# A change to a kernel

A Trainium2 kernel in Tile for eight cores. Each change is traced through the code before it is run; then its result is given, and at the end why.

## The inputs

From the reference program:

~~~python
kernel_name = 'mk_seq_preln_d1_jaxref_r4_4bebd8'
~~~

The reference program's inputs, by name, type and shape, before any split over the cores:

~~~text
L0_attn_x: bfloat16 [4, 2048, 256]
L0_attn_Wq: bfloat16 [256, 128]
L0_attn_bq: bfloat16 [128]
L0_attn_Wk: bfloat16 [256, 128]
L0_attn_bk: bfloat16 [128]
L0_attn_Wv: bfloat16 [256, 128]
L0_attn_bv: bfloat16 [128]
L0_attn_Wa: bfloat16 [256, 1]
L0_attn_ba: bfloat16 [1]
L0_attn_Wb: bfloat16 [256, 1]
L0_attn_bb: bfloat16 [1]
L0_attn_Wg: bfloat16 [256, 128]
L0_attn_bg: bfloat16 [128]
L0_attn_Wo: bfloat16 [128, 256]
L0_attn_bo: bfloat16 [256]
L0_ffn_gamma_x: bfloat16 [256]
L0_ffn_gamma_slot: bfloat16 [256]
L0_ffn_slot_embeds: bfloat16 [8, 128, 256]
L0_ffn_w1: bfloat16 [256, 1024]
L0_ffn_w2: bfloat16 [1024, 256]
~~~

## The kernel

This version passes the check below. Parts that the changes do not touch are left out, as marked.

~~~python
import numpy as np
import ml_dtypes
import concourse.bass as bass
import concourse.tile as tile
from concourse import mybir
from concourse.libnrt import PhysicalAddress, get_dma_mask_from_physical, logical_to_physical_core_id
F32 = mybir.dt.float32
BF = mybir.dt.bfloat16
ACT = mybir.ActivationFunctionType
ALU = mybir.AluOpType
AX = mybir.AxisListType
PIECES = [[0], [1], [2], [3], [4], [5], [6], [7]]
RG = [list(range(8))]
HEAD = 78.0
ZMIN = 1e-33
CORES = ("core_a", "core_b", "hbm")
def input_shard_spec():
    return {
        "L0_attn_x": (("core_a", "core_b"), "hbm", None),
        "L0_ffn_slot_embeds": (CORES, None, None),
    }
def _constants():
    i = np.arange(128)
    ident = (i[:, None] == i[None, :]).astype(np.float32)
    ms = []
    for l in range(6):
        m = 1 << l
        bs, bt = i[:, None] // m, i[None, :] // m
        ms.append(-((bs % 2 == 0) & (bt == bs + 1)).astype(np.float32))
    return np.concatenate([ident] + ms, axis=1).astype(ml_dtypes.bfloat16)
def kernel(tc: tile.TileContext, ins: dict, outs: list) -> None:
    nc = tc.nc
    out = outs[0]
    P = 128
    NT = 8
    x = ins["L0_attn_x"]
    W = {k: ins["L0_attn_W" + k] for k in "qkvabgo"}
# ... lines 38 to 40 left out
    odd = nc.inline_tensor(
        np.tile((np.arange(8) % 2).astype(np.float32)[:, None], (1, 128)), name="oddcore"
    )
    with tc.sbuf_pool(name="sb", bufs=1) as sb:
        ps_cm = tc.psum_pool(name="ps", bufs=1)
        ps, n1, n2 = ps_cm.__enter__(), 4, 2
        def one():
            return ps.tile([P, 512], F32, name="one", tag="one", bufs=n1)
        def oneb():
            return ps.tile([P, 1024], BF, name="oneb", tag="one", bufs=n1)
        def two():
            return ps.tile([P, 1024], F32, name="two", tag="two", bufs=n2)
        def twob():
            return ps.tile([P, 2048], BF, name="twob", tag="two", bufs=n2)
        v4 = lambda p_: p_[:, 0:512].rearrange("p (j t) -> p j t", t=P)
        G = [slice(0, 4), slice(4, 8)]
        xs = sb.tile([P, NT, 256], BF, name="xs")
# ... lines 58 to 61 left out
        consts = sb.tile([P, 7, P], BF, name="consts")
        cr = cst[:, :].rearrange("p (l t) -> p l t", l=7)
        wq = sb.tile([P, 2, P], BF, name="wq")
        wg = sb.tile([P, 2, P], BF, name="wg")
        wkv = sb.tile([P, 2, 256], BF, name="wkv")
        wab = sb.tile([P, 2, 2], BF, name="wab")
        wo = sb.tile([P, 256], BF, name="wo")
        se = sb.tile([P, 256], BF, name="se")
        w1 = sb.tile([P, 2, 1024], BF, name="w1")
        w2 = sb.tile([P, 8, 256], BF, name="w2")
        bkv = sb.tile([1, 256], BF, name="bkv")
        bo = sb.tile([1, 256], BF, name="bo")
        bob = sb.tile([P, 256], BF, name="bob")
        bcb = sb.tile([P, 4], BF, name="bcb")
        gam = sb.tile([P, 2, 2], BF, name="gam")
        hodd = sb.tile([P, 1], F32, name="hodd")
        row = lambda h: h.rearrange("(a n) -> a n", a=1)
        wr = lambda k: W[k].rearrange("(k p) c -> p k c", p=P)
        nc.sync.dma_start(out=consts[:, 0, :], in_=cr[:, 0, :])
        nc.sync.dma_start(out=wab[:, :, 0:1], in_=wr("a"))
        nc.sync.dma_start(out=wkv[:, :, 0:128], in_=wr("k"))
        nc.scalar.dma_start(out=wab[:, :, 1:2], in_=wr("b"))
        nc.sync.dma_start(out=wkv[:, :, 128:256], in_=wr("v"))
        nc.gpsimd.dma_start(out=bcb[:, 2:3], in_=row(b_["a"]).to_broadcast([P, 1]))
        nc.gpsimd.dma_start(out=bkv[0:1, 0:128], in_=row(b_["k"]))
        nc.gpsimd.dma_start(out=bkv[0:1, 128:256], in_=row(b_["v"]))
        nc.gpsimd.dma_start(out=bcb[:, 3:4], in_=row(b_["b"]).to_broadcast([P, 1]))
        nc.gpsimd.dma_start(out=bcb[:, 0:1], in_=b_["q"].rearrange("(p n) -> p n", n=1))
        nc.gpsimd.dma_start(out=bcb[:, 1:2], in_=b_["g"].rearrange("(p n) -> p n", n=1))
        nc.sync.dma_start(out=wq[:], in_=wr("q"))
        nc.sync.dma_start(out=wg[:], in_=wr("g"))
        nc.sync.dma_start(out=se[:], in_=ins["L0_ffn_slot_embeds"].rearrange("a p d -> (a p) d"))
        nc.sync.dma_start(out=consts[:, 1:7, :], in_=cr[:, 1:7, :])
        nc.sync.dma_start(out=gam[:, 0, :], in_=ins["L0_ffn_gamma_x"].rearrange("(k p) -> p k", p=P))
# ... lines 96 to 100 left out
        nc.sync.dma_start(out=w2[:], in_=ins["L0_ffn_w2"].rearrange("(k p) h -> p k h", p=P))
        ident = consts[:, 0, :]
        at_cm = tc.sbuf_pool(name="at", bufs=1)
        at = at_cm.__enter__()
        ones = sb.tile([1, P], BF, name="ones")
        nc.vector.memset(ones[:], 1.0)
        mhalf = sb.tile([P, NT], F32, name="mhalf")
        nc.vector.memset(mhalf[:], -0.5)
        warm = sb.tile([P, 512], BF, name="warm")
        nc.vector.memset(warm[:], 0.0)
        def heat(n):
            pw = one()
            for _ in range(n):
                nc.tensor.matmul(pw[:], warm[:, 0:P], warm[:], start=True, stop=True)
        Xs = [None] + [at.tile([P, NT, P], BF, name=f"X{l}") for l in range(1, 7)]
        for l in range(1, 6):
            nc.vector.memset(Xs[l][:].bitcast(F32), 0.0)
        heat(22)
        pin = tc.keep_in_program_order
        order = tc.manual_schedule(engines={mybir.EngineType.DVE, mybir.EngineType.Activation, mybir.EngineType.Pool})
        order.__enter__()
        def rpow(o, i, c, op):
            nc.gpsimd.tensor_scalar(o, i, c, None, op)
            nc.gpsimd.tensor_tensor(o, o, mhalf[:, 0:o.shape[1]], ALU.pow)
        ia = at.tile([P, NT, P], BF, name="ia")
        nc.scalar.copy(out=ia[:], in_=ident.unsqueeze(1).to_broadcast([P, NT, P]))
        nc.scalar.preload_act_table_set("sigmoid_and_others")
        st = at.tile([P, NT, 6], F32, name="st1")
        mv = at.tile([P, NT, 2], F32, name="mv1")
        rstd = at.tile([P, NT], F32, name="rstd1")
        nmr = at.tile([P, NT], F32, name="nmr1")
        xn = at.tile([P, NT, 256], BF, name="xn")
        xnT = at.tile([P, 2, NT, P], BF, name="xnT")
        bc = sb.tile([P, 4], F32, name="bc")
        for g in range(2):
            sl = G[g]
            for j in range(4 * g, 4 * g + 4):
                nc.vector.bn_stats(out=st[:, j, :], in_=xs[:, j, :])
            for j in range(4 * g, 4 * g + 4):
                nc.vector.bn_aggr(out=mv[:, j, :], in_=st[:, j, :])
            rpow(rstd[:, sl], mv[:, sl, 1], 1e-5, ALU.add)
        ptx = [[None, None], [None, None]]
        def xnt(g, k):
            e = nc.vector.tensor_copy if k == 0 else nc.scalar.copy
            e(out=xnT[:, k, G[g], :], in_=v4(ptx[g][k]))
        for g in range(2):
            sl = G[g]
            nc.vector.scalar_tensor_tensor(nmr[:, sl], mv[:, sl, 0], -1.0, rstd[:, sl], ALU.mult, ALU.mult)
            for j in range(4 * g, 4 * g + 4):
                if j % 4 != 1:
                    if j == 7:
                        xnt(0, 0)
                    nc.vector.tensor_scalar(xn[:, j, :], xs[:, j, :], mv[:, j, 0:1], rstd[:, j:j + 1],
                                            ALU.subtract, ALU.mult)
                else:
                    nc.scalar.activation(xn[:, j, :], xs[:, j, :], ACT.Identity, bias=nmr[:, j:j + 1], scale=rstd[:, j:j + 1])
            for k in range(2):
                ptx[g][k] = oneb()
                for j in range(4 * g, 4 * g + 4):
                    nc.tensor.transpose(ptx[g][k][:, (j % 4) * P:(j % 4 + 1) * P], xn[:, j, k * P:(k + 1) * P], ident)
        xnt(0, 1)
        xnt(1, 0)
        xnt(1, 1)
        nc.vector.tensor_copy(out=bc[:], in_=bcb[:])
        qT = at.tile([P, NT, P], BF, name="qT")
        gT = at.tile([P, NT, P], BF, name="gT")
        arow = at.tile([P, NT, P], F32, name="arow")
        brw = at.tile([P, NT, P], BF, name="brw")
        bcol = at.tile([P, NT], F32, name="bcol")
        a0b = at.tile([1, NT], BF, name="a0b")
        D = at.tile([P, NT, P], BF, name="D")
        Db = at.tile([P, NT, P], BF, name="Db")
        kn = at.tile([P, NT, P], BF, name="kn")
        bv_bk = at.tile([P, NT, 256], BF, name="bvbk")
        kss = at.tile([P, NT], F32, name="kss")
        kri = at.tile([P, NT], F32, name="kri")
        kjunk = at.tile([P, P], BF, name="kjunk")
        qg = at.tile([P, NT, P], BF, name="qg")
        nbg = at.tile([P, NT], F32, name="nbg")
        gC = at.tile([P, NT], F32, name="gC")
        dcol = at.tile([P, NT], F32, name="dcol")
        dk = at.tile([P, NT, P], BF, name="dk")
        gI = at.tile([P, NT, P], BF, name="gI")
        knT = at.tile([P, NT, P], BF, name="knT")
        B = at.tile([P, NT, P], BF, name="B")
        Bl = [at.tile([P, NT, P], BF, name=f"B{l}") for l in range(6)]
        T = at.tile([P, NT, P], BF, name="T")
        R = at.tile([P, NT, P], BF, name="R")
        wm = at.tile([P, 2], F32, name="wm")
        sej = at.tile([P, 256], F32, name="sej")
        xsc = at.tile([P, NT, 256], BF, name="xsc")
        woc = at.tile([P, 256], BF, name="woc")
        seT = sb.tile([P, 2, P], BF, name="seT")
        ssq = at.tile([P, 2], F32, name="ssq")
        sen = at.tile([P, 256], BF, name="sen")
        gcol = at.tile([P, 2], F32, name="gcol")
        gxc = sb.tile([P, 2], F32, name="gxc")
        SL = at.tile([P, 2, 5, P], BF, name="SL")
        MN = at.tile([P, 2, 5, 2, P], BF, name="MN")
        bc4 = lambda c, sl: c[:, sl].unsqueeze(2).to_broadcast([P, 4, P])
        fl = lambda t: t.rearrange("p j t -> p (j t)")
        mk = lambda l: consts[:, 1 + l, :].unsqueeze(1).to_broadcast([P, 4, P])
        def proj(g, kind):
            pp = one()
            for k in range(2):
                if kind in "ab":
                    lhs = wab[:, k, "ab".index(kind):"ab".index(kind) + 1].to_broadcast([P, P])
                else:
                    lhs = (wq if kind == "q" else wg)[:, k, :]
                nc.tensor.matmul(pp[:], lhs, xnT[:, k, G[g], :], start=(k == 0), stop=(k == 1))
            return pp
        def alpha(g):
            sl = G[g]
            pa = proj(g, "a")
            nc.scalar.activation(arow[:, sl, :], v4(pa), ACT.Sigmoid, bias=bc[:, 2:3])
            nc.vector.tensor_copy(out=a0b[0:1, sl], in_=arow[0:1, sl, 0])
            nc.vector.memset(arow[:, sl, 0:1], 0.0)
            nc.vector.tensor_tensor_scan(fl(D[:, sl, :]), fl(arow[:, sl, :]), fl(ia[:, sl, :]), 0.0, ALU.mult, ALU.add)
        pkv = []
        def kv(g):
            pk = two()
            for j in range(4 * g, 4 * g + 4):
                o = pk[:, (j % 4) * 256:(j % 4 + 1) * 256]
                nc.tensor.matmul(o, ones[:], bkv[:], start=True, stop=False)
                for k in range(2):
                    nc.tensor.matmul(o, xnT[:, k, j, :], wkv[:, k, :], start=False, stop=(k == 1))
            pkv.append(pk[:].rearrange("p (j t) -> p j t", t=256))
        def norms(g):
            for j in range(4 * g, 4 * g + 4):
                nc.scalar.activation(kjunk[:], pkv[g][:, j % 4, 0:P], ACT.Square, accum_out=kss[:, j:j + 1])
            rpow(kri[:, G[g]], kss[:, G[g]], 1e-24, ALU.max)
        def keys(g):
            nc.vector.tensor_mul(kn[:, G[g], :], pkv[g][:, :, 0:P], bc4(kri, G[g]))
            pt = oneb()
            for j in range(4 * g, 4 * g + 4):
                nc.tensor.transpose(pt[:, (j % 4) * P:(j % 4 + 1) * P], kn[:, j, :], ident)
            return pt
        def keys_t(g, pt):
            nc.vector.tensor_copy(out=knT[:, G[g], :], in_=v4(pt))
            pb2 = one()
            for j in range(4 * g, 4 * g + 4):
                nc.tensor.matmul(pb2[:, (j % 4) * P:(j % 4 + 1) * P], knT[:, j, :], knT[:, j, :], start=True, stop=True)
            return pb2
        def beta(g):
            pb = proj(g, "b")
            nc.scalar.activation(brw[:, G[g], :], v4(pb), ACT.Sigmoid, bias=bc[:, 3:4])
        def gram(g, pb2):
            sl = G[g]
            nc.vector.tensor_mul(B[:, sl, :], v4(pb2), Db[:, sl, :])
            nc.vector.tensor_mul(Bl[0][:, sl, :], B[:, sl, :], mk(0))
            pt = one()
            nc.tensor.matmul(pt[:], ident, ia[:, sl, :], start=True, stop=False)
            for j in range(4 * g, 4 * g + 4):
                nc.tensor.matmul(pt[:, (j % 4) * P:(j % 4 + 1) * P], Bl[0][:, j, :], ident, start=False, stop=(j % 4 == 3))
            nc.vector.tensor_mul(Bl[1][:, sl, :], B[:, sl, :], mk(1))
            nc.vector.tensor_add(R[:, sl, :], ia[:, sl, :], Bl[0][:, sl, :])
            nc.gpsimd.tensor_mul(Bl[3][:, sl, :], B[:, sl, :], mk(3))
            return pt
        alpha(0)
        kv(0)
        alpha(1)
        kv(1)
        norms(0)
        norms(1)
        beta(0)
        beta(1)
        nc.vector.tensor_copy(out=dcol[:], in_=D[:, :, P - 1])
        t0 = keys(0)
        nc.vector.tensor_mul(Db[:, G[0], :], D[:, G[0], :], brw[:, G[0], :])
        p0 = keys_t(0, t0)
        t1 = keys(1)
        nc.vector.tensor_mul(Db[:, G[1], :], D[:, G[1], :], brw[:, G[1], :])
        pz = one()
        for j in range(NT):
            for k in range(2):
                nc.tensor.matmul(pz[:, j:j + 1], xnT[:, k, j, :], wab[:, k, 1:2], start=(k == 0), stop=(k == 1))
        nc.scalar.activation(bcol[:], pz[:, 0:NT], ACT.Sigmoid, bias=bc[:, 3:4])
        for j in range(NT):
            nc.scalar.activation(bv_bk[:, j, 0:P], pkv[j // 4][:, j % 4, P:256], ACT.Copy, scale=bcol[:, j:j + 1])
        nc.scalar.activation(sej[:], se[:], ACT.Square, accum_out=ssq[:, 0:1])
        pt0 = gram(0, p0)
        nc.scalar.copy(out=T[:, G[0], :], in_=v4(pt0))
        p1 = keys_t(1, t1)
        pt1 = gram(1, p1)
        for l in range(4, 6):
            for g in range(2):
                nc.gpsimd.tensor_mul(Bl[l][:, G[g], :], B[:, G[g], :], mk(l))
        rpow(ssq[:, 1:2], ssq[:, 0:1], 1e-24, ALU.max)
        for g in range(2):
            nc.gpsimd.tensor_mul(dk[:, G[g], :], kn[:, G[g], :], bc4(dcol, G[g]))
        for g in range(2):
            nc.vector.tensor_mul(Bl[2][:, G[g], :], B[:, G[g], :], mk(2))
        pg, pgv = [], []
        def gamma():
            pc = one()
            for j in range(NT):
                nc.tensor.matmul(pc[:, j:j + 1], D[0:1, j, :], a0b[0:1, j:j + 1], start=True, stop=True)
            nc.vector.scalar_tensor_tensor(nbg[:], pc[:, 0:NT], -1.0, bcol[:], ALU.mult, ALU.mult)
            pg.append(two())
            for j in range(NT):
                nc.tensor.matmul(pg[0][:, j * P:(j + 1) * P], a0b[0:1, j:j + 1].to_broadcast([1, P]), D[0:1, j, :], start=True, stop=True)
            pgv.append(pg[0][:].rearrange("p (j t) -> p j t", t=P))
            nc.vector.tensor_copy(out=gC[:], in_=pgv[0][:, :, P - 1])
        def bk(js):
            for j in js:
                nc.vector.tensor_scalar(bv_bk[:, j, P:256], kn[:, j, :], nbg[:, j:j + 1], None, ALU.mult)
        pqg = {}
        def qgate(kind, g):
            w, dst, f, c_ = (wq, qT, ACT.Identity, 0) if kind == "q" else (wg, gT, ACT.Sigmoid, 1)
            if g == 0:
                pqg[kind] = two()
                for h in range(2):
                    for k in range(2):
                        nc.tensor.matmul(pqg[kind][:, 512 * h:512 * h + 512], w[:, k, :], xnT[:, k, G[h], :], start=(k == 0), stop=(k == 1))
            nc.scalar.activation(dst[:, G[g], :], v4(pqg[kind][:, 512 * g:512 * g + 512]), f, bias=bc[:, c_:c_ + 1])
            if kind == "q":
                nc.vector.tensor_mul(qg[:, G[g], :], qT[:, G[g], :], pgv[0][:, G[g], :])
        def slot_embeds():
            nc.vector.tensor_scalar(sen[:], se[:], ssq[:, 1:2], None, ALU.mult)
            nc.vector.tensor_copy(out=gxc[:], in_=gam[:, 0, :])
            nc.vector.scalar_tensor_tensor(gcol[:], gam[:, 0, :], 16.0, gam[:, 1, :], ALU.mult, ALU.mult)
            pt = oneb()
            for k in range(2):
                nc.tensor.transpose(pt[:, k * P:(k + 1) * P], sen[:, k * P:(k + 1) * P], ident)
            for k in range(2):
                nc.vector.tensor_scalar(seT[:, k, :], pt[:, k * P:(k + 1) * P], gcol[:, k:k + 1], None, ALU.mult)
        def centre(which):
            src, dst = (wo, woc) if which == 0 else (bob, bob)
            nc.scalar.activation(sej[:], src[:], ACT.Copy, scale=-1.0 / 256, accum_out=wm[:, which:which + 1])
            nc.gpsimd.tensor_scalar(dst[:], src[:], wm[:, which:which + 1], None, ALU.add)
        def state_init():
            for g in range(2):
                nc.gpsimd.tensor_mul(gI[:, G[g], :], ia[:, G[g], :], bc4(gC, G[g]))
            nc.gpsimd.memset(SL[:, :, 0, :], 0.0)
            for h in range(2):
                nc.gpsimd.tensor_copy(out=MN[:, h, 0, :, :], in_=ia[:, 0:2, :])
            nc.gpsimd.dma_start(out=hodd[:], in_=odd[bass.ds(pid, 1), :].rearrange("a p -> p a"))
        side = {
            1: [gamma, lambda: bk(range(0, 4))],
            2: [state_init, lambda: bk(range(4, 8)), lambda: qgate("q", 0)],
            3: [lambda: qgate("q", 1), slot_embeds],
            4: [lambda: qgate("g", 0), lambda: centre(0)],
            5: [lambda: qgate("g", 1), lambda: centre(1)],
        }
        for l in range(1, 7):
            m = 1 << l
            X = Xs[l]
            def cols(t, j0, j1, par):
                v = t[:, j0:j1, :].rearrange("p j (n two m) -> p (j n) two m", two=2, m=m)
                return v[:, :, par, :]
            def pv(p_):
                return p_[:, 0:256].rearrange("p (n m) -> p n m", m=m)
            def pj(p_, j):
                n = 64 // m
                return pv(p_)[:, (j % 4) * n:(j % 4 + 1) * n, :]
            if l < 6:
                for g in range(2):
                    if l == 1 and g == 1:
                        nc.scalar.copy(out=T[:, G[1], :], in_=v4(pt1))
                    px = one()
                    for j in range(4 * g, 4 * g + 4):
                        nc.tensor.matmul(pj(px, j), Bl[l][:, j, :], cols(T, j, j + 1, 0), start=True, stop=True)
                    nc.scalar.copy(out=cols(X, 4 * g, 4 * g + 4, 0), in_=pv(px))
                for g in range(2):
                    js = range(4 * g, 4 * g + 4)
                    pr = one()
                    for j in js:
                        nc.tensor.matmul(pj(pr, j), X[:, j, :], cols(R, j, j + 1, 1), start=True, stop=True)
                    ptt = one()
                    nc.tensor.matmul(pv(ptt), ident, cols(T, 4 * g, 4 * g + 4, 0), start=True, stop=False)
                    for j in js:
                        nc.tensor.matmul(pj(ptt, j), R[:, j, :], cols(X, j, j + 1, 0), start=False, stop=(j % 4 == 3))
                    nc.scalar.copy(out=cols(T, 4 * g, 4 * g + 4, 0), in_=pv(ptt))
                    nc.vector.tensor_add(cols(R, 4 * g, 4 * g + 4, 1), cols(R, 4 * g, 4 * g + 4, 1), pv(pr))
                for f in side[l]:
                    f()
            else:
                H = slice(64, 128)
                for g in range(2):
                    px = one()
                    for j in range(4 * g, 4 * g + 4):
                        nc.tensor.matmul(px[H, (j % 4) * 64:(j % 4 + 1) * 64], B[0:64, j, H], T[0:64, j, 0:64], start=True, stop=True)
                    nc.scalar.activation(X[H, G[g], 0:64], px[H, 0:256].rearrange("p (j t) -> p j t", t=64), ACT.Copy, scale=-1.0)
                for g in range(2):
                    pr = one()
                    for j in range(4 * g, 4 * g + 4):
                        nc.tensor.matmul(pr[0:64, (j % 4) * 64:(j % 4 + 1) * 64], X[H, j, 0:64], R[H, j, H], start=True, stop=True)
                    nc.vector.tensor_copy(out=R[0:64, G[g], H], in_=pr[0:64, 0:256].rearrange("p (j t) -> p j t", t=64))
        order.__exit__(None, None, None)
        seTall = sb.tile([P, 8, 2, P], BF, name="seTall")
        with tc.collective(replica_groups=RG, shared_outs=[seTall[:]], sems=1) as cc:
            (r,) = cc.sems
            inc = cc.remote_dma_broadcast_einops(seTall[:], seT[:], remote_sem=r, repeat="R p k f -> S p R k f")
            cc.wait_inc(r, inc, acquire=[seTall[:]])
        uw = at.tile([P, NT, 256], BF, name="uw")
        nwT = at.tile([P, NT, P], BF, name="nwT")
        Pm = at.tile([P, NT, P], BF, name="Pm")
        for h in (0, 2, 1, 3):
            pu = one()
            for jj in range(2):
                j = 2 * h + jj
                nc.tensor.matmul(pu[:, jj * 256:(jj + 1) * 256], R[:, j, :], bv_bk[:, j, :], start=True, stop=True)
            e = nc.scalar.copy if h in (0, 1) else nc.vector.tensor_copy
            e(out=uw[:, 2 * h:2 * h + 2, :], in_=pu[:].rearrange("p (j t) -> p j t", t=256))
        for h in (0, 2, 1, 3):
            pp = one()
            s2 = slice(2 * h, 2 * h + 2)
            nc.tensor.matmul(pp[:, 0:256], ident, gI[:, s2, :], start=True, stop=False)
            for jj in range(2):
                j = 2 * h + jj
                nc.tensor.matmul(pp[:, jj * P:(jj + 1) * P], uw[:, j, P:256], dk[:, j, :], start=False, stop=(jj == 1))
            e = nc.vector.tensor_copy if h in (0, 1) else nc.scalar.copy
            e(out=Pm[:, s2, :], in_=pp[:, 0:256].rearrange("p (j t) -> p j t", t=P))
        Ssend = at.tile([P, P], BF, name="Ssend")
        for c in range(4):
            for h in range(2):
                j = 4 * h + c
                pz = one()
                if c < 3:
                    nc.tensor.matmul(pz[:, P:256], Pm[:, j, :], MN[:, h, c, 0, :], start=True, stop=True)
                nc.tensor.matmul(pz[:, 256:384], MN[:, h, c, 0, :], Pm[:, j, :], start=True, stop=True)
                if c < 3:
                    nc.scalar.copy(out=MN[:, h, c + 1, :, :], in_=pz[:, P:384].rearrange("p (a t) -> p a t", t=P))
                else:
                    nc.scalar.copy(out=MN[:, h, 4, 1, :], in_=pz[:, 256:384])
                ps_ = one()
                nc.tensor.matmul(ps_[:, 0:P], dk[:, j, :], uw[:, j, 0:P], start=True, stop=(c == 0))
                if c > 0:
                    nc.tensor.matmul(ps_[:, 0:P], Pm[:, j, :], SL[:, h, c, :], start=False, stop=not (c == 3 and h == 1))
                if c == 3 and h == 1:
                    nc.tensor.matmul(ps_[:, 0:P], MN[:, 1, 4, 1, :], SL[:, 0, 4, :], start=False, stop=True)
                    nc.vector.tensor_copy(out=Ssend[:], in_=ps_[:, 0:P])
                else:
                    nc.vector.tensor_copy(out=SL[:, h, c + 1, :], in_=ps_[:, 0:P])
        Sall = at.tile([P, 8, P], BF, name="Sall")
        sin = at.tile([P, P], BF, name="sin")
        S4 = at.tile([P, P], BF, name="S4")
        with tc.collective(replica_groups=RG, shared_outs=[Sall[:]], sems=1) as cc:
            (r,) = cc.sems
            inc = cc.remote_dma_broadcast_einops(Sall[:], Ssend[:], remote_sem=r, repeat="R p f -> S p R f")
            cc.wait_inc(r, inc, acquire=[Sall[:]])
        pw = two()
        for g in range(2):
            for j in range(4 * g, 4 * g + 4):
                nc.tensor.matmul(pw[:, j * P:(j + 1) * P], bv_bk[:, j, P:256], R[:, j, :], start=True, stop=True)
            e = nc.vector.tensor_copy if g == 0 else nc.scalar.copy
            e(out=nwT[:, G[g], :], in_=v4(pw[:, 512 * g:512 * g + 512]))
        V1 = at.tile([P, NT, P], BF, name="V1")
        S0 = at.tile([P, NT, P], BF, name="S0")
        UT = at.tile([P, NT, P], BF, name="UT")
        PT = at.tile([P, NT, P], BF, name="PT")
        oT = sb.tile([P, NT, P], BF, name="oT")
        pv1 = two()
        for g in range(2):
            for c in range(4):
                j = 4 * g + c
                nc.tensor.matmul(pv1[:, j * P:(j + 1) * P], MN[:, g, c, 0, :], nwT[:, j, :], start=True, stop=True)
            e = nc.vector.tensor_copy if g == 0 else nc.scalar.copy
            e(out=V1[:, G[g], :], in_=v4(pv1[:, 512 * g:512 * g + 512]))
        pus, pss = two(), two()
        for g in range(2):
            for c in range(4):
                j = 4 * g + c
                nc.tensor.matmul(pus[:, j * P:(j + 1) * P], bv_bk[:, j, 0:P], R[:, j, :], start=(c == 0), stop=False)
                nc.tensor.matmul(pus[:, j * P:(j + 1) * P], SL[:, g, c, :], nwT[:, j, :], start=False, stop=False)
                nc.tensor.matmul(pss[:, j * P:(j + 1) * P], SL[:, g, c, :], ident, start=(c == 0), stop=False)
        p4s = one()
        nc.tensor.matmul(p4s[:, 0:P], ident, SL[:, 0, 4, :], start=True, stop=False)
        def centred(g):
            for j in range(4 * g, 4 * g + 4):
                pin(nc.vector.scalar_tensor_tensor(xsc[:, j, :], xs[:, j, :], mv[:, j, 0:1], bob[:], ALU.subtract, ALU.add))
        centred(0)
        def xt_start(o, g, k):
            for j in range(4 * g, 4 * g + 4):
                nc.tensor.matmul(o[:, (j % 4) * P:(j % 4 + 1) * P], xsc[:, j, k * P:(k + 1) * P], ident, start=(j % 4 == 0), stop=False)
        px = [[one()[:] for k in range(2)], None]
        for k in range(2):
            xt_start(px[0][k], 0, k)
        even = (pid // 2) * 2
        nc.vector.tensor_scalar(sin[:], Sall[:, bass.ds(even, 1), :].rearrange("p a f -> p (a f)"), hodd[:], None, ALU.mult)
        nc.tensor.matmul(p4s[:, 0:P], MN[:, 0, 4, 1, :], sin[:], start=False, stop=True)
        nc.vector.tensor_copy(out=S4[:], in_=p4s[:, 0:P])
        centred(1)
        st2 = sb.tile([P, NT, 6], F32, name="st2")
        mv2 = sb.tile([P, NT, 2], F32, name="mv2")
        r2 = sb.tile([P, NT], F32, name="r2")
        x1 = sb.tile([P, NT, 256], F32, name="x1")
        xc = sb.tile([P, NT, 256], BF, name="xc")
        xcT = sb.tile([P, 2, NT, P], BF, name="xcT")
        for g in range(2):
            sl = G[g]
            s_ = sin if g == 0 else S4
            hf = slice(512 * g, 512 * g + 512)
            nc.tensor.matmul(pus[:, hf], s_[:], V1[:, sl, :], start=False, stop=True)
            nc.scalar.copy(out=UT[:, sl, :], in_=v4(pus[:, hf]))
        junk = sb.tile([P, 1], F32, name="junk")
        for g in range(2):
            sl = G[g]
            s_ = sin if g == 0 else S4
            hf = slice(512 * g, 512 * g + 512)
            nc.tensor.matmul(pss[:, hf], s_[:], MN[:, g, 0:4, 1, :], start=False, stop=True)
            nc.scalar.copy(out=S0[:, sl, :], in_=v4(pss[:, hf]))
        nc.scalar.activation(junk[:], S4[:, 0:1], ACT.Exp, scale=0.0)
        q = lambda p_, j: p_[:, (j % 4) * P:(j % 4 + 1) * P]
        for g in range(2):
            p4 = one()
            for j in range(4 * g, 4 * g + 4):
                nc.tensor.matmul(q(p4, j), UT[:, j, :], qT[:, j, :], start=True, stop=True)
            nc.vector.tensor_mul(PT[:, G[g], :], v4(p4), D[:, G[g], :])
        for g in range(2):
            p5 = one()
            for j in range(4 * g, 4 * g + 4):
                nc.tensor.matmul(q(p5, j), kn[:, j, :], PT[:, j, :], start=True, stop=False)
                nc.tensor.matmul(q(p5, j), S0[:, j, :], qg[:, j, :], start=False, stop=True)
            nc.vector.tensor_mul(oT[:, G[g], :], v4(p5), gT[:, G[g], :])
        def xc_start(g):
            t = two()
            for h in range(2):
                nc.tensor.matmul(t[:, 512 * h:512 * h + 512], ident, xsc[:, 4 * g + 2 * h:4 * g + 2 * h + 2, :], start=True, stop=False)
            return t
        t = two()
        px[1] = [t[:, 0:512], t[:, 512:1024]]
        for k in range(2):
            xt_start(px[1][k], 1, k)
        py = [xc_start(0), None]
        for g in range(2):
            for k in range(2):
                nc.tensor.matmul(px[g][k], woc[:, k * P:(k + 1) * P], oT[:, G[g], :], start=False, stop=True)
            for k in range(2):
                e = nc.vector.tensor_copy if k == 0 else nc.scalar.copy
                e(out=xcT[:, k, G[g], :], in_=v4(px[g][k]))
            if g == 1:
                py[1] = xc_start(1)
            for jj in range(4):
                nc.tensor.matmul(py[g][:, jj * 256:(jj + 1) * 256], oT[:, 4 * g + jj, :], woc[:], start=False, stop=(jj % 2 == 1))
            nc.scalar.copy(out=xc[:, G[g], :], in_=py[g][:].rearrange("p (j t) -> p j t", t=256))
        ps_cm.__exit__(None, None, None)
        ps_cm = tc.psum_pool(name="psb", bufs=1, reuse_waits="tile")
        ps, n1, n2 = ps_cm.__enter__(), 2, 3
        def ln2(g):
            sl = G[g]
            for j in range(4 * g, 4 * g + 4):
                nc.vector.bn_stats(out=st2[:, j, :], in_=xc[:, j, :])
            for j in range(4 * g, 4 * g + 4):
                nc.vector.bn_aggr(out=mv2[:, j, :], in_=st2[:, j, :])
            rpow(r2[:, sl], mv2[:, sl, 1], 3.90625e-32, ALU.max)
# ... lines 547 to 549 left out
        E1 = ff.tile([P, NT, 1024], BF, name="E1")
        nm = ff.tile([P, NT], F32, name="nm")
        nm1 = ff.tile([P, NT], F32, name="nm1")
        z1 = ff.tile([P, NT], F32, name="z1")
        xw = ff.tile([P, NT, 257], BF, name="xw")
        wt = ff.tile([P, NT], F32, name="wt")
        wr2 = ff.tile([P, NT], F32, name="wr2")
        cn4 = ff.tile([P, 1], F32, name="cn4")
        cb = ff.tile([P, 1], BF, name="cb")
        cr1 = ff.tile([1, 1], BF, name="cr1")
        cneg = ff.tile([P, 1], F32, name="cneg")
        ET = ff.tile([P, 8, 1024], BF, name="ET")
        with tc.manual_schedule(engines={mybir.EngineType.DVE, mybir.EngineType.Activation}):
# ... lines 563 to 576 left out
        pt = oneb()
# ... lines 578 to 589 left out
        def transpose_e1(j0):
            pt = twob()
            for jj in range(2):
                for e in range(8):
                    o = 1024 * jj + e * P
                    nc.tensor.transpose(pt[:, o:o + P], E1[:, j0 + jj, e * P:(e + 1) * P], ident)
            return pt
        def store_et(pt, j0, copy):
            for jj in range(2):
                j = j0 + jj
                copy(out=ET[:, :, j * P:(j + 1) * P], in_=pt[:, 1024 * jj:1024 * jj + 1024].rearrange("p (e t) -> p e t", t=P))
        for j0 in (0, 2):
            store_et(transpose_e1(j0), j0, nc.scalar.copy)
        stg = ff.tile([P, 8, 260], BF, name="stg")
        rcv = ff.tile([P, 8, 260], BF, name="rcv")
        prc = ff.tile([P, 8, 256], BF, name="prc")
        zs = ff.tile([P, 8], F32, name="zs")
        rz = ff.tile([P, 8], F32, name="rz")
        bad = ff.tile([P, 1], F32, name="bad")
        bad8 = ff.tile([P, 8], F32, name="bad8")
# ... lines 610 to 625 left out
        evs = [ff.tile([P, 8, 256], BF, name=f"ev{j}") for j in range(NT)]
        flag = ff.tile([1, 1], mybir.dt.int32, name="flag")
        onec = ff.tile([P, 1], BF, name="onec")
        nc.vector.memset(onec[:], 1.0)
        fsum = ff.tile([P, 1], BF, name="fsum")
        def tail(first):
            hT = ff.tile([P, 8, 512], BF, name="hT", tag="hT")
            stp = ff.tile([P, 4, 256], BF, name="stp", tag="stp")
            with tc.collective(replica_groups=RG, shared_outs=[rcv[:], prc[:]] + [e[:] for e in evs], sems=2 * NT + 4) as cc:
                body(first, hT, stp, cc)
        def body(first, hT, stp, cc):
# ... lines 637 to 651 left out
            with tc.manual_schedule(engines={mybir.EngineType.DVE, mybir.EngineType.Activation}):
                lsv = rcv[:].rearrange("p (b h) f -> p b h f", h=2)
                wgt = ff.tile([P, 4, 2], F32, name="wgt", tag="wgt")
                zz = ff.tile([P, 4, 2], F32, name="zz", tag="zz")
                dc = ff.tile([P, 4], F32, name="dc", tag="dc")
# ... lines 657 to 666 left out
                dg = ff.tile([P, 4, 2, P], BF, name="dg", tag="dg")
                slT = ff.tile([P, 2, 4, P], BF, name="slT", tag="slT")
# ... lines 669 to 752 left out
        def exact_dispatch():
            xh = ff.tile([P, NT, 256], BF, name="xh")
# ... lines 755 to 762 left out
            for e in range(8):
# ... lines 764 to 768 left out
                nms = ff.tile([P, 1], F32, name="nms", tag="nms", bufs=2)
# ... lines 770 to 772 left out
                E2T = ff.tile([P, 1024], BF, name="E2T", tag="E2T", bufs=2)
# ... lines 774 to 777 left out
                E2 = ff.tile([P, NT, P], BF, name="E2", tag="E2", bufs=2)
# ... lines 779 to 793 left out
~~~

## The check

Each version is built for the chip and then run in the instruction-level simulator with its race detector on. The run must end, and the outputs must be finite and agree with the reference within bounds. A version can fail by a data race, a semaphore race, a deadlock, NaN or inf, wrong values, a read of memory that it has not written, or a refusal by the build. The simulator fills memory that was never written with NaN and refuses most reads of bytes that still belong to an earlier tile. Tile gives a tile its slot at its first write; tiles of one tag take their slots in the order in which the code first writes them, while other ready work may be reordered; a deadlock over slots is found when the kernel is built. The race detector takes semaphore waits and drains, with what follows from them, as order. Queue order serves between TensorE's matmuls and transposes, except in the row-tile case below; on another engine it does not order a compute instruction's write after an earlier compute instruction's read, whatever the distance. It also counts as data races, when nothing orders them, two engines on one PSUM bank and 32-partition quadrant, reads included; two matmuls from different row tiles of one tiling mode into one bank and quadrant; and two Pool instructions in which different Q7 cores both read or both write the same 16 partitions, the cores being counted from each operand's start partition. A wait on an engine's compute instruction covers its earlier compute instructions. Most reads of SBUF or PSUM bytes last written under another tensor's name are refused, padding included.

## Change 1, to the kernel above

~~~diff
--- before.py
+++ after.py
@@ -115,10 +115,11 @@
         Xs = [None] + [at.tile([P, NT, P], BF, name=f"X{l}") for l in range(1, 7)]
         for l in range(1, 6):
             nc.vector.memset(Xs[l][:].bitcast(F32), 0.0)
-        heat(22)
         pin = tc.keep_in_program_order
-        order = tc.manual_schedule(engines={mybir.EngineType.DVE, mybir.EngineType.Activation, mybir.EngineType.Pool})
+        order = tc.manual_schedule(
+            engines={mybir.EngineType.PE, mybir.EngineType.DVE, mybir.EngineType.Activation, mybir.EngineType.Pool})
         order.__enter__()
+        heat(17)
         def rpow(o, i, c, op):
             nc.gpsimd.tensor_scalar(o, i, c, None, op)
             nc.gpsimd.tensor_tensor(o, o, mhalf[:, 0:o.shape[1]], ALU.pow)
@@ -158,6 +159,7 @@
                 ptx[g][k] = oneb()
                 for j in range(4 * g, 4 * g + 4):
                     nc.tensor.transpose(ptx[g][k][:, (j % 4) * P:(j % 4 + 1) * P], xn[:, j, k * P:(k + 1) * P], ident)
+            heat(3 - g)
         xnt(0, 1)
         xnt(1, 0)
         xnt(1, 1)
@@ -217,14 +219,15 @@
             nc.vector.memset(arow[:, sl, 0:1], 0.0)
             nc.vector.tensor_tensor_scan(fl(D[:, sl, :]), fl(arow[:, sl, :]), fl(ia[:, sl, :]), 0.0, ALU.mult, ALU.add)
         pkv = []
-        def kv(g):
-            pk = two()
-            for j in range(4 * g, 4 * g + 4):
-                o = pk[:, (j % 4) * 256:(j % 4 + 1) * 256]
-                nc.tensor.matmul(o, ones[:], bkv[:], start=True, stop=False)
+        def kv(g, c):
+            if c == 0:
+                pkv.append(two()[:].rearrange("p (j t) -> p j t", t=256))
+            cs = slice(c * P, (c + 1) * P)
+            for j in range(4 * g, 4 * g + 4):
+                o = pkv[g][:, j % 4, cs]
+                nc.tensor.matmul(o, ones[:], bkv[:, cs], start=True, stop=False)
                 for k in range(2):
-                    nc.tensor.matmul(o, xnT[:, k, j, :], wkv[:, k, :], start=False, stop=(k == 1))
-            pkv.append(pk[:].rearrange("p (j t) -> p j t", t=256))
+                    nc.tensor.matmul(o, xnT[:, k, j, :], wkv[:, k, cs], start=False, stop=(k == 1))
         def norms(g):
             for j in range(4 * g, 4 * g + 4):
                 nc.scalar.activation(kjunk[:], pkv[g][:, j % 4, 0:P], ACT.Square, accum_out=kss[:, j:j + 1])
@@ -245,46 +248,54 @@
             pb = proj(g, "b")
             nc.scalar.activation(brw[:, G[g], :], v4(pb), ACT.Sigmoid, bias=bc[:, 3:4])
         def gram(g, pb2):
+            nc.vector.tensor_mul(B[:, G[g], :], v4(pb2), Db[:, G[g], :])
+            nc.vector.tensor_mul(Bl[0][:, G[g], :], B[:, G[g], :], mk(0))
+        def level0(g):
+            pt = one()
+            nc.tensor.matmul(pt[:], ident, ia[:, G[g], :], start=True, stop=False)
+            for j in range(4 * g, 4 * g + 4):
+                nc.tensor.matmul(pt[:, (j % 4) * P:(j % 4 + 1) * P], Bl[0][:, j, :], ident, start=False, stop=(j % 4 == 3))
+            nc.scalar.copy(out=T[:, G[g], :], in_=v4(pt))
+        def level0_r(g):
             sl = G[g]
-            nc.vector.tensor_mul(B[:, sl, :], v4(pb2), Db[:, sl, :])
-            nc.vector.tensor_mul(Bl[0][:, sl, :], B[:, sl, :], mk(0))
-            pt = one()
-            nc.tensor.matmul(pt[:], ident, ia[:, sl, :], start=True, stop=False)
-            for j in range(4 * g, 4 * g + 4):
-                nc.tensor.matmul(pt[:, (j % 4) * P:(j % 4 + 1) * P], Bl[0][:, j, :], ident, start=False, stop=(j % 4 == 3))
             nc.vector.tensor_mul(Bl[1][:, sl, :], B[:, sl, :], mk(1))
             nc.vector.tensor_add(R[:, sl, :], ia[:, sl, :], Bl[0][:, sl, :])
-            nc.gpsimd.tensor_mul(Bl[3][:, sl, :], B[:, sl, :], mk(3))
-            return pt
+        def beta_v(js):
+            for j in js:
+                nc.scalar.activation(bv_bk[:, j, 0:P], pkv[j // 4][:, j % 4, P:256], ACT.Copy, scale=bcol[:, j:j + 1])
         alpha(0)
-        kv(0)
         alpha(1)
-        kv(1)
+        kv(0, 0)
+        kv(1, 0)
         norms(0)
         norms(1)
         beta(0)
         beta(1)
+        kv(0, 1)
+        kv(1, 1)
+        pz = one()
+        for j in range(NT):
+            for k in range(2):
+                nc.tensor.matmul(pz[:, j:j + 1], xnT[:, k, j, :], wab[:, k, 1:2], start=(k == 0), stop=(k == 1))
         nc.vector.tensor_copy(out=dcol[:], in_=D[:, :, P - 1])
         t0 = keys(0)
         nc.vector.tensor_mul(Db[:, G[0], :], D[:, G[0], :], brw[:, G[0], :])
         p0 = keys_t(0, t0)
         t1 = keys(1)
         nc.vector.tensor_mul(Db[:, G[1], :], D[:, G[1], :], brw[:, G[1], :])
-        pz = one()
-        for j in range(NT):
-            for k in range(2):
-                nc.tensor.matmul(pz[:, j:j + 1], xnT[:, k, j, :], wab[:, k, 1:2], start=(k == 0), stop=(k == 1))
         nc.scalar.activation(bcol[:], pz[:, 0:NT], ACT.Sigmoid, bias=bc[:, 3:4])
-        for j in range(NT):
-            nc.scalar.activation(bv_bk[:, j, 0:P], pkv[j // 4][:, j % 4, P:256], ACT.Copy, scale=bcol[:, j:j + 1])
-        nc.scalar.activation(sej[:], se[:], ACT.Square, accum_out=ssq[:, 0:1])
-        pt0 = gram(0, p0)
-        nc.scalar.copy(out=T[:, G[0], :], in_=v4(pt0))
+        beta_v(range(0, 6))
+        gram(0, p0)
         p1 = keys_t(1, t1)
-        pt1 = gram(1, p1)
-        for l in range(4, 6):
+        level0(0)
+        level0_r(0)
+        gram(1, p1)
+        beta_v(range(6, 8))
+        level0_r(1)
+        for l in range(3, 6):
             for g in range(2):
                 nc.gpsimd.tensor_mul(Bl[l][:, G[g], :], B[:, G[g], :], mk(l))
+        nc.scalar.activation(sej[:], se[:], ACT.Square, accum_out=ssq[:, 0:1])
         rpow(ssq[:, 1:2], ssq[:, 0:1], 1e-24, ALU.max)
         for g in range(2):
             nc.gpsimd.tensor_mul(dk[:, G[g], :], kn[:, G[g], :], bc4(dcol, G[g]))
@@ -305,16 +316,19 @@
             for j in js:
                 nc.vector.tensor_scalar(bv_bk[:, j, P:256], kn[:, j, :], nbg[:, j:j + 1], None, ALU.mult)
         pqg = {}
-        def qgate(kind, g):
-            w, dst, f, c_ = (wq, qT, ACT.Identity, 0) if kind == "q" else (wg, gT, ACT.Sigmoid, 1)
+        def qg_mm(kind, g):
             if g == 0:
                 pqg[kind] = two()
-                for h in range(2):
-                    for k in range(2):
-                        nc.tensor.matmul(pqg[kind][:, 512 * h:512 * h + 512], w[:, k, :], xnT[:, k, G[h], :], start=(k == 0), stop=(k == 1))
-            nc.scalar.activation(dst[:, G[g], :], v4(pqg[kind][:, 512 * g:512 * g + 512]), f, bias=bc[:, c_:c_ + 1])
-            if kind == "q":
-                nc.vector.tensor_mul(qg[:, G[g], :], qT[:, G[g], :], pgv[0][:, G[g], :])
+            for k in range(2):
+                nc.tensor.matmul(pqg[kind][:, 512 * g:512 * g + 512], (wq if kind == "q" else wg)[:, k, :], xnT[:, k, G[g], :],
+                                 start=(k == 0), stop=(k == 1))
+        def q_out(h):
+            nc.scalar.activation(qT[:, 2 * h:2 * h + 2, :], pqg["q"][:, 256 * h:256 * h + 256].rearrange("p (j t) -> p j t", t=P),
+                                 ACT.Identity, bias=bc[:, 0:1])
+        def g_out(g):
+            return nc.scalar.activation(gT[:, G[g], :], v4(pqg["g"][:, 512 * g:512 * g + 512]), ACT.Sigmoid, bias=bc[:, 1:2])
+        def q_gamma(g):
+            nc.vector.tensor_mul(qg[:, G[g], :], qT[:, G[g], :], pgv[0][:, G[g], :])
         def slot_embeds():
             nc.vector.tensor_scalar(sen[:], se[:], ssq[:, 1:2], None, ALU.mult)
             nc.vector.tensor_copy(out=gxc[:], in_=gam[:, 0, :])
@@ -336,11 +350,12 @@
                 nc.gpsimd.tensor_copy(out=MN[:, h, 0, :, :], in_=ia[:, 0:2, :])
             nc.gpsimd.dma_start(out=hodd[:], in_=odd[bass.ds(pid, 1), :].rearrange("a p -> p a"))
         side = {
-            1: [gamma, lambda: bk(range(0, 4))],
-            2: [state_init, lambda: bk(range(4, 8)), lambda: qgate("q", 0)],
-            3: [lambda: qgate("q", 1), slot_embeds],
-            4: [lambda: qgate("g", 0), lambda: centre(0)],
-            5: [lambda: qgate("g", 1), lambda: centre(1)],
+            1: ([lambda: qg_mm("q", 0)], [lambda: qg_mm("q", 1), gamma, lambda: bk(range(0, 4))]),
+            2: ([lambda: q_out(0)], [state_init, lambda: bk(range(4, 8))]),
+            3: ([lambda: q_out(1)], [slot_embeds]),
+            4: ([lambda: q_out(2)], [lambda: q_gamma(0)]),
+            5: ([lambda: q_out(3)], [lambda: q_gamma(1)]),
+            6: ([], [lambda: centre(0), lambda: centre(1)]),
         }
         for l in range(1, 7):
             m = 1 << l
@@ -356,11 +371,13 @@
             if l < 6:
                 for g in range(2):
                     if l == 1 and g == 1:
-                        nc.scalar.copy(out=T[:, G[1], :], in_=v4(pt1))
+                        level0(1)
                     px = one()
                     for j in range(4 * g, 4 * g + 4):
                         nc.tensor.matmul(pj(px, j), Bl[l][:, j, :], cols(T, j, j + 1, 0), start=True, stop=True)
                     nc.scalar.copy(out=cols(X, 4 * g, 4 * g + 4, 0), in_=pv(px))
+                for f in side[l][0]:
+                    f()
                 for g in range(2):
                     js = range(4 * g, 4 * g + 4)
                     pr = one()
@@ -372,7 +389,7 @@
                         nc.tensor.matmul(pj(ptt, j), R[:, j, :], cols(X, j, j + 1, 0), start=False, stop=(j % 4 == 3))
                     nc.scalar.copy(out=cols(T, 4 * g, 4 * g + 4, 0), in_=pv(ptt))
                     nc.vector.tensor_add(cols(R, 4 * g, 4 * g + 4, 1), cols(R, 4 * g, 4 * g + 4, 1), pv(pr))
-                for f in side[l]:
+                for f in side[l][1]:
                     f()
             else:
                 H = slice(64, 128)
@@ -386,6 +403,8 @@
                     for j in range(4 * g, 4 * g + 4):
                         nc.tensor.matmul(pr[0:64, (j % 4) * 64:(j % 4 + 1) * 64], X[H, j, 0:64], R[H, j, H], start=True, stop=True)
                     nc.vector.tensor_copy(out=R[0:64, G[g], H], in_=pr[0:64, 0:256].rearrange("p (j t) -> p j t", t=64))
+                for f in side[l][1]:
+                    f()
         order.__exit__(None, None, None)
         seTall = sb.tile([P, 8, 2, P], BF, name="seTall")
         with tc.collective(replica_groups=RG, shared_outs=[seTall[:]], sems=1) as cc:
@@ -457,6 +476,9 @@
                 nc.tensor.matmul(pv1[:, j * P:(j + 1) * P], MN[:, g, c, 0, :], nwT[:, j, :], start=True, stop=True)
             e = nc.vector.tensor_copy if g == 0 else nc.scalar.copy
             e(out=V1[:, G[g], :], in_=v4(pv1[:, 512 * g:512 * g + 512]))
+        for g in range(2):
+            qg_mm("g", g)
+            pin(g_out(g))
         pus, pss = two(), two()
         for g in range(2):
             for c in range(4):
@@ -500,7 +522,7 @@
             hf = slice(512 * g, 512 * g + 512)
             nc.tensor.matmul(pss[:, hf], s_[:], MN[:, g, 0:4, 1, :], start=False, stop=True)
             nc.scalar.copy(out=S0[:, sl, :], in_=v4(pss[:, hf]))
-        nc.scalar.activation(junk[:], S4[:, 0:1], ACT.Exp, scale=0.0)
+        pin(nc.scalar.activation(junk[:], S4[:, 0:1], ACT.Exp, scale=0.0))
         q = lambda p_, j: p_[:, (j % 4) * P:(j % 4 + 1) * P]
         for g in range(2):
             p4 = one()
~~~

### Trace

1. The hunks in diff order.
   - `heat(22)` becomes `heat(17)`, and PE joins the ordered engines (tag "one").
   - `heat(3 - g)` is added after each transpose group (tag "one").
   - `kv(g)` splits into `kv(g, c)`, with halves of 128 columns (tag "two", two banks per tile).
   - `gram` splits into `gram`, `level0`, `level0_r`; `beta_v` is new; `Bl[3]` moves to the later Pool loop; `pz` and `sej` move.
   - `qgate` splits into `qg_mm`, `q_out`, `g_out`, `q_gamma`.
   - `side` becomes pairs of lists; `centre` moves to level 6.
   - The gate projection moves after `V1`, with `pin`; the `junk` Exp gets a `pin`.

2. PSUM space. "one" has 4 slots of one bank, "two" has 2 slots of two banks: 4 + 4 = 8 banks, unchanged. No SBUF tile is added.

3. Can PE in program order lock up at the first tiles of "one"? First writes go heat17, ptx00, ptx01, heat(3), ptx10, ptx11, heat(2). The first four fill the slots. ptx10 and ptx11 can take the slots of heat17 and heat(3), which have only PE writes, or that of ptx00. ptx00's reader `xnt(0, 0)` is on DVE before xn of j = 7, and needs only the first transpose group. heat(2) then takes the remaining one of those three slots. ptx01's reader `xnt(0, 1)` is later in the code, but it is on ACT and needs no heat matmul. No cycle. `heat` reads `warm`, written in full by `nc.vector.memset(warm[:], 0.0)`; nothing reads its output.

4. Does splitting `kv` destroy sums? Bank 0 of pkv[0] holds j = 0, 1 (columns 0 to 511), bank 1 holds j = 2, 3. `kv(0, 0)` at j = 0 writes columns 0:128: bias with `start=True`, then k = 0, 1. At j = 1 it writes 256:384, and `start=True` clears the bits of the whole bank. The Trainium skill states on its PSUM page that only bits are cleared and the data stay, and by then j = 0 has had all three matmuls. `kv(0, 1)` at j = 0 clears the bits again and writes 128:256; the c = 0 group is already complete. The last, j = 3, writes 896:1024 in bank 1. No group is open when another starts, because PE is in program order here. Operand shapes are [1,128] by [1,128], then [128,128] by [128,128], all legal.

5. Bank collision between `norms` and `kv(g, 1)`? `norms(0)` on ACT reads columns 0:128 of each j while `kv(0, 1)` writes 128:256 of the same bank. The columns differ but the bank and quadrants are shared, so this would be a race if unordered. Tile's tracker orders any two engines on the same bank of one tensor, so `kv(0, 1)` waits for `norms(0)`, and `keys(0)`, later in code, waits for `kv(0, 1)`. Does that wait close a loop? ACT before norms holds only the two alpha Sigmoids, fed by projections ahead of kv on PE. The beta Sigmoids follow norms on ACT, and beta's two tiles plus alpha's two fit four slots even before release. No loop.

6. "one" through the keys. The order is pz, t0, p0, t1, p1, level0(0). pz is freed by the `bcol` Sigmoid, which needs only pz. t0 is freed by the knT copy that p0 itself needs. So pz, p0, t1 are live, with t0's slot free for p1 if needed. DVE runs kn0, Db0, knT0, kn1, Db1, B0, Bl[0] of g = 0, knT1, `level0_r(0)`, then `gram(1)`. p1 needs knT1, after `gram(0)` has freed p0. level0(0) needs Bl[0] of g = 0, already ahead; `level0_r(0)` needs no PE result beyond it. The chain moves forward on every engine.

7. New readers against writers. `T` for group 1 is written inside `level0(1)` at l = 1, g = 1, before the px matmuls that read it. `R` and `Bl[1]` come from `level0_r` for both groups before the loop. `Bl[3]` now comes from `for l in range(3, 6)`, before level 3. `bv_bk[:, j, 0:P]` is covered by ranges 0..5 and 6..7. `ssq[:, 0:1]` is written by the moved Square ahead of its `rpow`. No printed line still uses `pt1` or `qgate`.

8. "two" in order: pkv0, pkv1, q, pg, pw, pv1, g, pus, pss. q is first written at l = 1, after `beta_v(range(0, 6))` and `beta_v(range(6, 8))` in code; pkv0's last reader is j = 3 and pkv1's is j = 7. Both are ACT instructions ahead of the level 1 copies and need only pkv and bcol. pg in `gamma` takes the other slot. q is freed by `q_out(3)` at l = 5, pg by `q_gamma(1)` at l = 5. pw therefore finds a slot, and nothing inside the levels asks for a third.

9. Indices of q. `q_out(h)` reads columns 256h to 256h + 255 for j = 2h, 2h + 1, which equals j * 128. h = 0 at l = 2 reads 0:256, h = 3 at l = 5 reads 768:1024; `qg_mm("q", 0)` and `("q", 1)` at l = 1 wrote 0:512 and 512:1024. `q_gamma(0)` at l = 4 needs h = 0, 1 (l = 2, 3); `q_gamma(1)` at the end of l = 5 needs h = 2, 3 (l = 4 and earlier in l = 5). pgv exists from l = 1. The code holds every producer ahead of its consumer.

10. The level loop with PE ordered. At l = 1 the slots go px0, level0(1), px1, pr0, ptt0, pr1, ptt1, and then `gamma`'s pc. px0 is freed by the ACT copy into X, which pr0 needs anyway. The DVE add into R waits for ptt0's read of R, which is ahead of pr1 on PE. In the middle, l = 3 adds `slot_embeds`' one tile, freed by two DVE scalings. At l = 6 px0, px1, pr0, pr1 fill four slots; `centre` runs after them on ACT and Pool, with no PSUM.

11. Does the late `centre` leave `woc` or `bob` unwritten? `woc` is read first by the px[g][k] matmuls after the second collective and `bob` by `centred(0)`; both lie later than level 6, so tracked dependencies order them. The shared `sej` gives a write after write that Tile orders.

12. The gate outside the ordered block. pqg["g"] comes after pv1 and can take pw's slot, freed by the nwT copies. Each half fills one bank, k = 0 with start and k = 1 accumulating. pus and pss then need pv1 and g freed: the V1 copies and the two `g_out` instructions, none of which waits for `sin` or the second collective. Pinned ACT order g_out(0), g_out(1), later junk, follows the data. `gT` is written before the oT products; `xnT` and `wg` are still live. The builder of `pin` is not printed, but the same call already wraps an instruction.

13. The left-out lines of `body` and `exact_dispatch` are not altered. The riskiest access is `kv(g, 1)` writing a bank that `norms(g)` reads; Tile's same-bank ordering closes it, and the in-order PE slot chains all advance. A pass is forecast, with a residual risk of an unseen scheduling cycle.

Verdict before the run: it passes the check (chance of passing: 83 in 100).

### Result

The version passed the check.

## Why change 1 passed

A near version deadlocked:

~~~text
concourse.bass_interp.DeadlockException: Deadlock detected!
Tile two_649 (needed by I-650, InstMatmult from kernel.py::323) is waiting for a slot of tag 'two' (without tag= or offset=, a tile's tag is its name) of pool 'ps' (bufs=2); all of that tag's slots are held by two_485, two_526.
If the tiles on a line above must be live at the same time, raise bufs= for their tag or give some of them another tag.
Core 0, ins I-651, InstMatmult from kernel.py::323 deadlocked waiting for instruction I-650, InstMatmult from kernel.py::323 to start in instruction I-651
[cut]
~~~

From that version to this one:

~~~diff
--- before.py
+++ after.py
@@ -327,5 +327,5 @@
                                  ACT.Identity, bias=bc[:, 0:1])
         def g_out(g):
-            nc.scalar.activation(gT[:, G[g], :], v4(pqg["g"][:, 512 * g:512 * g + 512]), ACT.Sigmoid, bias=bc[:, 1:2])
+            return nc.scalar.activation(gT[:, G[g], :], v4(pqg["g"][:, 512 * g:512 * g + 512]), ACT.Sigmoid, bias=bc[:, 1:2])
         def q_gamma(g):
             nc.vector.tensor_mul(qg[:, G[g], :], qT[:, G[g], :], pgv[0][:, G[g], :])
@@ -354,7 +354,7 @@
             2: ([lambda: q_out(0)], [state_init, lambda: bk(range(4, 8))]),
             3: ([lambda: q_out(1)], [slot_embeds]),
-            4: ([lambda: q_out(2), lambda: qg_mm("g", 0)], [lambda: q_gamma(0)]),
-            5: ([lambda: q_out(3), lambda: qg_mm("g", 1)], [lambda: q_gamma(1)]),
-            6: ([], [lambda: g_out(0), lambda: g_out(1), lambda: centre(0), lambda: centre(1)]),
+            4: ([lambda: q_out(2)], [lambda: q_gamma(0)]),
+            5: ([lambda: q_out(3)], [lambda: q_gamma(1)]),
+            6: ([], [lambda: centre(0), lambda: centre(1)]),
         }
         for l in range(1, 7):
@@ -477,4 +477,7 @@
             e = nc.vector.tensor_copy if g == 0 else nc.scalar.copy
             e(out=V1[:, G[g], :], in_=v4(pv1[:, 512 * g:512 * g + 512]))
+        for g in range(2):
+            qg_mm("g", g)
+            pin(g_out(g))
         pus, pss = two(), two()
         for g in range(2):
@@ -520,5 +523,5 @@
             nc.tensor.matmul(pss[:, hf], s_[:], MN[:, g, 0:4, 1, :], start=False, stop=True)
             nc.scalar.copy(out=S0[:, sl, :], in_=v4(pss[:, hf]))
-        nc.scalar.activation(junk[:], S4[:, 0:1], ACT.Exp, scale=0.0)
+        pin(nc.scalar.activation(junk[:], S4[:, 0:1], ACT.Exp, scale=0.0))
         q = lambda p_, j: p_[:, (j % 4) * P:(j % 4 + 1) * P]
         for g in range(2):
~~~

The easiest place to break was tag "two", which has two slots (`n1, n2 = ps_cm.__enter__(), 4, 2`), once PE joined `tc.manual_schedule`. From level 1, `pqg["q"]` holds one slot and `pg[0]` the other. Their last readers are `q_out(3)` and `q_gamma(1)`, both at level 5. No third "two" tile may therefore be needed on PE before those readers can run.

The near version called `qg_mm("g", 0)` in level 4's first list. Its message says a matmul's tile `two_649` waits for a slot of 'two' held by `two_485` and `two_526`. By the hunk's line numbers, line 323 is the matmul in `qg_mm`. The level 1 calls for q are the same in the version that passed, so the waiting tile is the "g" one, and the two holders are q and pg. On the ordered PE queue that matmul stood ahead of level 4's `pr` and `ptt` matmuls. ACT had to copy `ptt` before reaching `q_out(3)`, and `q_gamma(1)` needs `q_out(3)`. So the slots could be freed only by work behind the waiting matmul.

Here `side` holds no "g" projection. `qg_mm("g", g)` comes after V1, outside the ordered block, where `pw`'s slot is freed by the `nwT` copies. `pw` itself is first written after level 5 has released q and pg.

The rule, that a tile takes its slot at first write and a full tag waits, comes from the stated check and the message.

On a chip. No chip run of this version is shown, and a pass in the simulator leaves that open.

The trace in hindsight. Step 8 decided it: it lists q, pg, pw in order and places both releases at level 5, adding that "nothing inside the levels asks for a third". That is the condition the near version broke. Step 12 covers the moved gate projection.

Step 5 is false where it says "ACT before norms holds only the two alpha Sigmoids". Ahead of them ACT also has the `ia` copy, the Identity activations for j = 1 and 5, `xnt(0, 1)` and `xnt(1, 1)`. All precede `kv` in the code, so no loop arises.

The pass settles the residual doubt over an unseen scheduling cycle and over pinning `g_out`. No step rested on the left-out lines.

To carry over. When TensorE is put under a program-order schedule, check for each newly placed first write of a PSUM tag that the readers freeing its slot do not depend on matmuls placed after it on that queue.
